# PSUM layout for the second message round: block counts over four banks of ps4, second-norm products moved to psA

A Trainium2 kernel in raw Bass, reviewed for correctness before it was run.

## The reference

~~~python
import numpy as np
import jax
import jax.numpy as jnp
def _softmax(x, axis=-1):
    return jax.nn.softmax(x, axis=axis)
def _gelu(x):
    return jax.nn.gelu(x, approximate=True)
def _silu(x):
    return jax.nn.silu(x)
def _sigmoid(x):
    return jax.nn.sigmoid(x)
def _layernorm(x, axis=-1, eps=1e-05):
    m = jnp.mean(x, axis=axis, keepdims=True)
    v = jnp.var(x, axis=axis, keepdims=True)
    return (x - m) / jnp.sqrt(v + eps)
def _scatter_add(tgt, idx, src, axis=0):
    return tgt.at[idx].add(src)
def _segment_sum(src, seg, n):
    return jax.ops.segment_sum(src, seg, n)
kernel_name = 'mk_gnn_resnorm_d4_gnn_r16_2a0c18'
def setup_inputs(seed: int=0):
    np.random.seed(seed)
    _w = jnp.asarray
    def _rec_inputs():
        import jax
        import jax.numpy as jnp
        _gk = jax.random.key(seed)
        x = -0.0003713 + 1 * jax.random.normal(jax.random.fold_in(_gk, 1), (6250, 128), jnp.float32)
        src = jax.random.randint(jax.random.fold_in(_gk, 2), (100000,), 0, 6250, jnp.int32)
        dst = jax.random.randint(jax.random.fold_in(_gk, 3), (100000,), 0, 6250, jnp.int32)
        _o = jnp.argsort(dst, stable=True)
        src = src[_o]
        dst = dst[_o]
        edge_attr_16 = 0.000254156 + 0.999948 * jax.random.normal(jax.random.fold_in(_gk, 13), (100000, 16), jnp.float32)
        edge_type_8 = jax.random.randint(jax.random.fold_in(_gk, 15), (100000,), 0, 8, jnp.int32)
        edge_weight = jax.random.uniform(jax.random.fold_in(_gk, 16), (100000,), jnp.float32, 0.0, 1)
        return (x, src, dst, edge_attr_16, edge_type_8, edge_weight)
    x, src, dst, edge_attr_16, edge_type_8, edge_weight = _rec_inputs()
    def _L0_gnn_setup():
        import jax, jax.numpy as jnp
        import numpy as np
        N_NODES = 6250
        N_EDGES = 50000
        D_IN = 128
        D_OUT = 128
        E_DIM = 16
        key = jax.random.key(seed)
        k1, k2, k3, k4, k5 = jax.random.split(key, 5)
        x = jax.random.normal(k1, (N_NODES, D_IN), dtype=jnp.float32)
        edge_index = jax.random.randint(k2, (2, N_EDGES), 0, N_NODES, dtype=jnp.int64)
        edge_attr = jax.random.normal(k3, (N_EDGES, E_DIM), dtype=jnp.float32)
        W = jax.random.uniform(k4, (D_IN, D_OUT), dtype=jnp.float32, minval=-1.0, maxval=1.0) * float(np.sqrt(6.0 / (D_IN + D_OUT)))
        edge_w = jax.random.uniform(k5, (E_DIM, D_OUT), dtype=jnp.float32, minval=-1.0, maxval=1.0) * float(np.sqrt(6.0 / (E_DIM + D_OUT)))
        b = jnp.zeros((D_OUT,), dtype=jnp.float32)
        return {'x': x, 'edge_index': edge_index, 'edge_attr': edge_attr, 'W': W, 'edge_w': edge_w, 'b': b}
    _L0_gnn_all = _L0_gnn_setup()
    _L0_gnn_in = {k: v for k, v in _L0_gnn_all.items() if k in ('W', 'edge_w', 'b')}
    del _L0_gnn_all
    def _L1_gnn_setup():
        import jax, jax.numpy as jnp
        import numpy as np
        N_NODES = 3125
        N_EDGES = 50000
        N_RELS = 8
        IN_FEATS = 128
        OUT_FEATS = 128
        key = jax.random.key(seed)
        k = jax.random.split(key, 7)
        stdv = 1.0 / np.sqrt(IN_FEATS)
        return {'h': jax.random.normal(k[0], (N_NODES, IN_FEATS), dtype=jnp.float32), 'edge_norm': jax.random.uniform(k[1], (N_EDGES,), dtype=jnp.float32), 'edge_types': jax.random.randint(k[2], (N_EDGES,), 0, N_RELS, dtype=jnp.int32), 'src': jax.random.randint(k[3], (N_EDGES,), 0, N_NODES, dtype=jnp.int32), 'dst': jax.random.randint(k[4], (N_EDGES,), 0, N_NODES, dtype=jnp.int32), 'weight': jax.random.uniform(k[5], (N_RELS, IN_FEATS, OUT_FEATS), jnp.float32, -stdv, stdv), 'bias': jax.random.uniform(k[6], (OUT_FEATS,), jnp.float32, -stdv, stdv)}
    _L1_gnn_all = _L1_gnn_setup()
    _L1_gnn_in = {k: v for k, v in _L1_gnn_all.items() if k in ('weight', 'bias')}
    del _L1_gnn_all
    def _L2_gnn_setup():
        import jax, jax.numpy as jnp
        import numpy as np
        N_NODES = 3125
        N_EDGES = 50000
        IN_CH = 128
        OUT_CH = 128
        MLP_HID = 64
        key = jax.random.key(seed)
        ks = jax.random.split(key, 8)
        x = jax.random.normal(ks[0], (N_NODES, IN_CH), dtype=jnp.float32)
        edge_index = jax.random.randint(ks[1], (2, N_EDGES), 0, N_NODES, dtype=jnp.int64)
        s1 = 1.0 / np.sqrt(2 * IN_CH)
        mlp_w1 = jax.random.uniform(ks[2], (2 * IN_CH, MLP_HID), jnp.float32, -s1, s1)
        mlp_b1 = jax.random.uniform(ks[3], (MLP_HID,), jnp.float32, -s1, s1)
        s2 = 1.0 / np.sqrt(MLP_HID)
        mlp_w2 = jax.random.uniform(ks[4], (MLP_HID, 1), jnp.float32, -s2, s2)
        mlp_b2 = jax.random.uniform(ks[5], (1,), jnp.float32, -s2, s2)
        s3 = 1.0 / np.sqrt(IN_CH)
        conv_w = jax.random.uniform(ks[6], (IN_CH, OUT_CH), jnp.float32, -s3, s3)
        conv_b = jnp.zeros((OUT_CH,), jnp.float32)
        return {'x': x, 'edge_index': edge_index, 'mlp_w1': mlp_w1, 'mlp_b1': mlp_b1, 'mlp_w2': mlp_w2, 'mlp_b2': mlp_b2, 'conv_w': conv_w, 'conv_b': conv_b}
    _L2_gnn_all = _L2_gnn_setup()
    _L2_gnn_in = {k: v for k, v in _L2_gnn_all.items() if k in ('mlp_w1', 'mlp_b1', 'mlp_w2', 'mlp_b2', 'conv_w', 'conv_b')}
    del _L2_gnn_all
    def _L3_gnn_setup():
        import jax, jax.numpy as jnp
        import numpy as np
        N_NODES = 3125
        N_EDGES = 37500
        HIDDEN = 128
        N_LAYERS = 4
        key = jax.random.key(seed)
        ks = jax.random.split(key, 6)
        x = jax.random.normal(ks[0], (N_NODES, HIDDEN), dtype=jnp.float32)
        edge_index = jax.random.randint(ks[1], (2, N_EDGES), 0, N_NODES, dtype=jnp.int64)
        batch = jax.random.randint(ks[2], (N_NODES,), 0, 64, dtype=jnp.int64)
        scale = 1.0 / np.sqrt(HIDDEN)
        W1 = jax.random.normal(ks[3], (N_LAYERS, HIDDEN, HIDDEN), dtype=jnp.float32) * scale
        b1 = jnp.zeros((N_LAYERS, HIDDEN), dtype=jnp.float32)
        W2 = jax.random.normal(ks[4], (N_LAYERS, HIDDEN, HIDDEN), dtype=jnp.float32) * scale
        b2 = jnp.zeros((N_LAYERS, HIDDEN), dtype=jnp.float32)
        return {'x': x, 'edge_index': edge_index, 'batch': batch, 'W1': W1, 'b1': b1, 'W2': W2, 'b2': b2}
    _L3_gnn_all = _L3_gnn_setup()
    _L3_gnn_in = {k: v for k, v in _L3_gnn_all.items() if k in ('W1', 'b1', 'W2', 'b2')}
    del _L3_gnn_all
    return {'x': x, 'src': src, 'dst': dst, 'edge_attr_16': edge_attr_16, 'edge_type_8': edge_type_8, 'edge_weight': edge_weight, 'L0_gnn_W': _L0_gnn_in['W'], 'L0_gnn_edge_w': _L0_gnn_in['edge_w'], 'L0_gnn_b': _L0_gnn_in['b'], 'L1_gnn_weight': _L1_gnn_in['weight'], 'L1_gnn_bias': _L1_gnn_in['bias'], 'L2_gnn_mlp_w1': _L2_gnn_in['mlp_w1'], 'L2_gnn_mlp_b1': _L2_gnn_in['mlp_b1'], 'L2_gnn_mlp_w2': _L2_gnn_in['mlp_w2'], 'L2_gnn_mlp_b2': _L2_gnn_in['mlp_b2'], 'L2_gnn_conv_w': _L2_gnn_in['conv_w'], 'L2_gnn_conv_b': _L2_gnn_in['conv_b'], 'L3_gnn_W1': _L3_gnn_in['W1'], 'L3_gnn_b1': _L3_gnn_in['b1'], 'L3_gnn_W2': _L3_gnn_in['W2'], 'L3_gnn_b2': _L3_gnn_in['b2']}
def reference(x, src, dst, edge_attr_16, edge_type_8, edge_weight, L0_gnn_W, L0_gnn_edge_w, L0_gnn_b, L1_gnn_weight, L1_gnn_bias, L2_gnn_mlp_w1, L2_gnn_mlp_b1, L2_gnn_mlp_w2, L2_gnn_mlp_b2, L2_gnn_conv_w, L2_gnn_conv_b, L3_gnn_W1, L3_gnn_b1, L3_gnn_W2, L3_gnn_b2):
    import jax
    import jax.numpy as jnp
    def _L0_gnn_ref(x, edge_index, edge_attr, W, edge_w, b):
        import jax, jax.numpy as jnp
        import numpy as np
        N_NODES = 6250
        N_EDGES = 50000
        D_IN = 128
        D_OUT = 128
        E_DIM = 16
        src, dst = (edge_index[0], edge_index[1])
        xw = x @ W
        ew = edge_attr @ edge_w
        msg = xw[src] * ew
        out = jax.ops.segment_sum(msg, dst, num_segments=x.shape[0])
        out = out + b
        return out
    def _L1_gnn_ref(h, edge_norm, edge_types, src, dst, weight, bias):
        import jax, jax.numpy as jnp
        import numpy as np
        N_NODES = 3125
        N_EDGES = 50000
        N_RELS = 8
        IN_FEATS = 128
        OUT_FEATS = 128
        ht = jnp.einsum('ni,rio->nro', h, weight)
        msg = ht[src, edge_types] * edge_norm[:, None]
        out = jax.ops.segment_sum(msg, dst, num_segments=h.shape[0])
        out = out + bias
        return jax.nn.relu(out)
    def _L2_gnn_ref(x, edge_index, mlp_w1, mlp_b1, mlp_w2, mlp_b2, conv_w, conv_b):
        import jax, jax.numpy as jnp
        import numpy as np
        N_NODES = 3125
        N_EDGES = 50000
        IN_CH = 128
        OUT_CH = 128
        MLP_HID = 64
        n = x.shape[0]
        row, col = (edge_index[0], edge_index[1])
        edge_feat = jnp.concatenate([x[row], x[col]], axis=-1)
        h = jax.nn.gelu(edge_feat @ mlp_w1 + mlp_b1, approximate=False)
        edge_weight = jax.nn.sigmoid(h @ mlp_w2 + mlp_b2)[:, 0]
        loop = jnp.arange(n, dtype=row.dtype)
        row_f = jnp.concatenate([row, loop])
        col_f = jnp.concatenate([col, loop])
        ew_f = jnp.concatenate([edge_weight, jnp.ones((n,), x.dtype)])
        deg = jax.ops.segment_sum(ew_f, col_f, num_segments=n)
        dinv = jnp.where(deg > 0, jax.lax.rsqrt(deg), 0.0)
        norm = dinv[row_f] * ew_f * dinv[col_f]
        xt = x @ conv_w
        msg = xt[row_f] * norm[:, None]
        out = jax.ops.segment_sum(msg, col_f, num_segments=n)
        return out + conv_b
    def _L3_gnn_ref(x, edge_index, batch, W1, b1, W2, b2):
        import jax, jax.numpy as jnp
        import numpy as np
        N_NODES = 3125
        N_EDGES = 37500
        HIDDEN = 128
        N_LAYERS = 4
        src = edge_index[0]
        dst = edge_index[1]
        n = x.shape[0]
        for l in range(N_LAYERS):
            agg = jax.ops.segment_sum(x[src], dst, num_segments=n)
            h = x + agg
            h = jnp.maximum(h @ W1[l] + b1[l], 0.0)
            x = h @ W2[l] + b2[l]
        return x
    edge_index = jnp.stack([src, dst])
    batch0 = jnp.zeros((6250,), jnp.int32)
    x = _layernorm(x + _L0_gnn_ref(x, edge_index, edge_attr_16, L0_gnn_W, L0_gnn_edge_w, L0_gnn_b), axis=-1)
    x = _layernorm(x + _L1_gnn_ref(x, edge_weight, edge_type_8, src, dst, L1_gnn_weight, L1_gnn_bias), axis=-1)
    x = _layernorm(x + _L2_gnn_ref(x, edge_index, L2_gnn_mlp_w1, L2_gnn_mlp_b1, L2_gnn_mlp_w2, L2_gnn_mlp_b2, L2_gnn_conv_w, L2_gnn_conv_b), axis=-1)
    x = _layernorm(x + _L3_gnn_ref(x, edge_index, batch0, L3_gnn_W1, L3_gnn_b1, L3_gnn_W2, L3_gnn_b2), axis=-1)
    return x
_drawn_inputs = setup_inputs
def setup_inputs(seed=0):
    import zlib
    import numpy as np
    out = dict(_drawn_inputs(seed))
    spreads = {'L0_gnn_b': (0.0, 0.1),
     'L2_gnn_conv_b': (0.0, 0.1),
     'L3_gnn_b1': (0.0, 0.434),
     'L3_gnn_b2': (0.0, 0.312)}
    factors = {'edge_weight': 3.364,
     'L2_gnn_mlp_w1': 5.55,
     'L2_gnn_mlp_b1': 50.428,
     'L2_gnn_mlp_w2': 6.833}
    for name, (base, spread) in spreads.items():
        noise = np.random.default_rng([zlib.crc32(name.encode()), seed]).standard_normal(out[name].shape)
        drawn = base * np.exp(spread * noise) if base else spread * noise
        out[name] = jnp.asarray(drawn.astype(out[name].dtype))
    for name, factor in factors.items():
        out[name] = (out[name] * factor).astype(out[name].dtype)
    return out
~~~

## The kernel before

This version passed the check below.

Parts that the change does not touch are left out, as marked.

~~~python
from contextlib import ExitStack
import concourse.bass as bass
from concourse import mybir
F32 = mybir.dt.float32
I32 = mybir.dt.int32
F16 = mybir.dt.float16
BF16 = mybir.dt.bfloat16
ALU = mybir.AluOpType
ACT = mybir.ActivationFunctionType
AXX = mybir.AxisListType.X
P = 128
D = 128
HID = 64
EDIM = 16
RELS = 8
LAYERS = 4
TPG = 8
GE = TPG * P
EPS = 1e-5
TB = 32
KS = 4
BT = 5
BE = BT * P
EXACT = 256
NS = 7
NEAR = 2
BODY = 2 * NS
HB = 16
FIRST = 2.0 ** 10
LOW = 2.0 ** 12
EXPONENT = 0x7F800000
def gnn_program(nc, x, src, dst, edge_attr, edge_type, edge_weight, W0, edge_w, b0, W1r, bias1,
                mlp_w1, mlp_b1, mlp_w2, mlp_b2, conv_w, conv_b, L3W1, L3b1, L3W2, L3b2, out):
    N = x.shape[0]
    E = src.shape[0]
    NG = -(-E // GE)
    NIT = NG // 2
    FULL = E // GE
    TAIL = E - FULL * GE
    TAILP = TAIL // TPG
    NBODY = NG // BODY
    HALFB = BODY // 2
    NB = -(-N // P)
    NPAD = NB * P
    CB = 7
    NCH = NB // CB
    CW = CB * P
    LASTROWS = N - (NB - 1) * P
    MAXBASE = NPAD - P
    NT = NPAD // TB
    SG = -(-NB // KS)
    BN = SG * TB
    TS = KS * BN
    NCB = 14
    CC = NCB * TB
    NCI = NT // (2 * NCB)
    XW = BT * KS * P + BT * BN + TS + 2 * TPG * HID + TPG * D + RELS * D
    assert NG == 2 * NIT and NG == FULL + 1 and TAIL % TPG == 0 and NB == CB * NCH
    assert NT == 4 * NIT and NT == 2 * NCB * NCI and E >= BE and NG == BODY * NBODY and NPAD <= HB * HB * TB
    with ExitStack() as ctx:
        def sb(name, shape, dt=F32):
            return ctx.enter_context(nc.sbuf_tensor(name, shape, dt))
        def sem(name):
            return ctx.enter_context(nc.semaphore(name))
        def sem2(name):
            return [sem(f"{name}{b}") for b in range(2)]
        def scratch(name, shape, dt=F32):
            return nc.dram_tensor(name, shape, dt, kind="Internal").ap()
# ... lines 69 to 82 left out
        X = big[:, 2 * NPAD:3 * NPAD]
# ... lines 84 to 86 left out
        WS = TPG * (HID + D)
# ... lines 88 to 91 left out
        MW = (GE + TPG * NB) // 2
# ... lines 93 to 109 left out
        HC = NG * TPG // 2
# ... lines 111 to 185 left out
        WA = sb("WA", [P, D])
        WB = sb("WB", [P, D])
# ... lines 188 to 197 left out
        RSRC, RDST, RTYP, RWGT = range(4)
# ... lines 199 to 202 left out
        psS = [ctx.enter_context(nc.psum_tensor(f"psS{b}", [P, 512], F32)) for b in range(2)]
        psA = ctx.enter_context(nc.psum_tensor("psA", [P, 1024], F32))
        ps4 = ctx.enter_context(nc.psum_tensor("ps4", [P, 2048], F32))
# ... lines 206 to 251 left out
        USES = NG // NS
# ... lines 253 to 307 left out
        NF = phase("nf", 6, "dma")
        LAST = LAYERS - 1
# ... lines 310 to 322 left out
        l_stored = sem("l_stored")
        def pass_waits(eng):
            eng.sem_inc(s_gate, 1)
        def as_row(v):
# ... lines 327 to 338 left out
        HALVES = ((0, 4), (4, CB))
        def own_group(c):
            return 8 + 12 * c
        def window(base, w):
            if isinstance(w, int) and w == 0:
                return bass.ds(base, P)
            at = nc.s_assert_within(base + w * P, 0, MAXBASE, skip_runtime_bounds_check_because=
                                    "more than one window only from base 0")
            return bass.ds(at, P)
        def window_count(eng):
            return (eng.value_load(nwini[0:1, 0:1], min_val=1, max_val=NB),
                    eng.value_load(nwini[0:1, 1:2], min_val=0, max_val=NB - 1))
        def turned(b):
            return ps4[:, b * 512:(b + 1) * 512].bitcast(BF16)
        def group_of(body, n):
            return n % 2, body * HALFB + n // 2, n % NS, body * (BODY // NS) + n // NS
        def bank(k):
            return ps4[:, 1024 + (k % 2) * 512:1024 + (k % 2) * 512 + BN]
        def blocks(ap):
            return ap.rearrange("p (b f) -> p b f", f=D)
        def low_sums(r):
            return psA[:, r * 512:r * 512 + CC]
        def hidden_sums(c, lo, hi):
            return psA[:, lo:hi] if c % 2 == 0 else psS[lo // 512][:, 0:hi - lo]
        def final_sums(c):
            return ps4[:, c % 2 * 1024:(c % 2 + 1) * 1024]
        def own_sums(c):
            return ps4[:, c % 2 * 1024:c % 2 * 1024 + CW]
        SCALE = 11
        def scale_step(l, k):
            return l * SCALE + k
        def dense_flag(eng):
            return eng.value_load(densei[0:1, 0:1], min_val=0, max_val=1)
        R1N, R2N = 0, NIT
        NSTEP = 2 * NIT
        ALLW = 16 * (TPG + 10)
# ... lines 375 to 381 left out
        def _(sp):
# ... lines 383 to 394 left out
            for c in range(NCH):
                sp.wait_ge(N0["ev"], c + 1)
                sp.dma_start(xw_rows[c * CW:(c + 1) * CW, :].rearrange("(b p) f -> p b f", p=P), blocks(msg[:, c % 2, 0:CW])
                             ).then_inc(s_rows[c % 2], 16)
# ... lines 399 to 409 left out
            def next_attr(b, it, g, parts):
                sp.wait_ge(s_attrp[b], it + 1)
                pass_waits(sp)
                load_attr(b, g, parts)
            def load_keys(u, m):
# ... lines 415 to 417 left out
            def keys_step(b, n):
                sp.wait_ge(b_oh[b], n + 2)
                pass_waits(sp)
                load_keys(b, n * 2 + 2 + b)
            def block_stored(b, n):
                sp.wait_ge(b_dma[b], n * 16 + 16)
                sp.sem_inc(b_free[b], 1)
            def block_traffic(n0, attrs):
# ... lines 426 to 453 left out
            def load_window(b, base, w, q):
                sp.wait_ge(m_exp[b], q + 1)
                pass_waits(sp)
                sp.dma_start(bwin[:, b, :], b3_rows[window(base, w), :]).then_inc(m_bwin[b], 16)
            def window_base(it, b):
                return sp.value_load(basei[0:1, bass.ds(it * 2 + b, 1)], min_val=0, max_val=MAXBASE)
            def keep_rows(k, g, rows):
                sp.wait_ge(m_weighed, g + 3)
                pass_waits(sp)
                sp.dma_start(xg_rows[rows, :].rearrange("p (j f) -> p j f", f=D), wide[k][:, :, HID:]).then_inc(w_back[k], 16)
            def load_sources(b, g):
                sp.dma_start(draft[b][:, 0:GE], srcq_list[g, :].broadcast_to([P, GE])).then_inc(s_side[b], 16)
            def keep_marks(b, pair, rows):
                sp.wait_ge(e_ohT[b], pair + 1)
                pass_waits(sp)
                sp.dma_start(marks_rows[rows, :], draft[b]).then_inc(s_rows[b], 16)
            with sp.If(more > 0):
                with sp.Fori(0, NBODY) as body:
                    for n in range(BODY):
# ... lines 473 to 480 left out
                        sp.wait_ge(s_rows[b], marks_kept(b, pair))
                        pass_waits(sp)
            with sp.If(more < 1):
                for g in range(2):
# ... lines 485 to 498 left out
            for b in range(2):
                sp.wait_ge(s_rows[b], marks_kept(b, NIT - 1))
                sp.wait_ge(m_h[b], NIT * nwin + 1)
            pass_waits(sp)
            def fetch_back(g):
                k = g % NS
                if g >= NS:
                    sp.wait_ge(r_seg[(g - NS) % 2], (R2b.g0 + (g - NS) // 2 + 1) * nwin + 1)
                    pass_waits(sp)
                sp.dma_start(back[k], xg_rows[g * P:(g + 1) * P, :]).then_inc(w_back[k], 16)
                sp.dma_start(sources[k], marks_rows[g * P:(g + 1) * P, :]).then_inc(w_back[k], 16)
# ... lines 510 to 520 left out
            for u in range(2):
                sp.wait_ge(b_dma[u], 16 * NSTEP)
            pass_waits(sp)
            dense = dense_flag(sp)
            def load_half(i, r):
# ... lines 526 to 530 left out
            def next_half(i, r, turn):
                sp.wait_ge(a_done[r], turn + 1)
                pass_waits(sp)
                load_half(i, r)
            with sp.If(dense > 0):
# ... lines 536 to 562 left out
        def _(pool):
# ... lines 564 to 568 left out
            def gathers(it, idx_ready, gathered, table):
                for b in range(2):
                    pool.wait_ge(idx_ready[b], it + 1)
                    pass_waits(pool)
                    for j in range(TPG):
                        pool.indirect_dma_start(G[:, b, j * D:(j + 1) * D], None, table[:, :],
# ... lines 575 to 600 left out
            for g in range(NG):
                if g >= NEAR:
                    pool.wait_ge(r_seg[(g - NEAR) % 2], nwin * (R1.g0 + (g - NEAR) // 2 + 1) + 1)
                    pass_waits(pool)
                gather_group(g, ht_rows, reli, slots)
            zero_acc(n_st, 2 * NCH)
            pool.wait_ge(N2["dma"], 48 * NCH)
            for g in range(NG):
                if g >= NS:
                    pool.wait_ge(w_back[g % NS], wide_kept(g // NS - 1))
                if g >= NEAR:
                    pool.wait_ge(m_h[(g - NEAR) % 2], nwin * ((g - NEAR) // 2) + 2)
                    pass_waits(pool)
                for j in range(TPG):
                    pool.indirect_dma_start(wide[g % NS][:, j, :], None, axt_rows[:, :],
# ... lines 616 to 639 left out
            with pool.Fori(0, LAST) as l:
                gathered_layer(l)
                for c in range(NCH):
                    pool.wait_ge(l_xo, l * NCH + c + 1)
                    pass_waits(pool)
                    pool.dma_start(x_rows.rearrange("(b p) f -> p b f", p=P)[:, c * CB:(c + 1) * CB, :],
                                   blocks(l3stage[c % 2][:, :])).then_inc(l_dma, 16)
# ... lines 647 to 655 left out
        def _(act):
# ... lines 657 to 665 left out
            def setup_turn(c):
                act.wait_ge(N0["t2"], c + 1)
                act.copy(setupT[c % 2][:, :], psA[:, 0:CW]).then_inc(N0["xT"], 1)
            def setup_store(c):
                act.wait_ge(N0["tb"], c + 1)
                if c >= 2:
                    act.wait_ge(s_rows[c % 2], 16 * (c // 2))
                act.copy(msg[:, c % 2, 0:CW], ps4[:, 1024:1024 + CW]).then_inc(N0["ev"], 1)
            setup_turn(0)
            loads = [(W1s[:, :, :], W1r.rearrange("r i o -> i r o")),
# ... lines 676 to 682 left out
                setup_turn(c)
                setup_store(c - 1)
            setup_store(NCH - 1)
            for o, i in loads:
                act.dma_start(o, i).then_inc(c_tail, 16)
            act.wait_ge(s_plan, 1)
            nwin, more = window_count(act)
            def stage_idx(b, it, free, count, idx_ready, lists):
                act.wait_ge(free[b], count + 1)
                pass_waits(act)
                act.copy(idx[:, b, :], lists[:, bass.ds(it * (2 * TPG) + b * TPG, TPG)]).then_inc(idx_ready[b], 1)
            def index_round(R, lists, l=0):
                with act.Fori(0, NIT) as it:
                    for b in range(2):
                        stage_idx(b, it, r_seg, (l * NIT + it + R.g0) * nwin, m_idx, lists)
            def block_stage(u, n, bank=bank):
                m = n * 2 + u
                act.wait_ge(b_free[u], n + 1)
                for k in range(KS):
                    act.wait_ge(b_bank, m * KS + 2 * KS + k + 1)
                    act.copy(Astage[:, u, :, k, :], bank(k).rearrange("p (s n) -> p s n", n=TB)).then_inc(b_ev, 1)
                act.wait_ge(b_ev, m * KS + KS + 2)
                pass_waits(act)
                act.dma_start(A_rows[bass.ds(m, 1), :, :].rearrange("a p c -> (a p) c"),
                              Astage[:, u, :, :, :].rearrange("p s k n -> p (s k n)")).then_inc(b_dma[u], 16)
            def squares(p, c):
                act.wait_ge(n_dv, c * p["steps"] + (p["dv0"] + p["centred"]))
                act.activation(sq[:, :], y[:, :], ACT.Square).then_inc(n_sq, 1)
            def root(p, c):
                act.wait_ge(n_dv, c * p["steps"] + (p["dv0"] + p["varied"]))
                act.activation(stat[:, 2, :], stat[:, 1, :], ACT.Sqrt).then_inc(n_sq, 1)
            def keep(p, c):
                act.wait_ge(n_xn, c + p["xn0"] + 1)
                pass_waits(act)
                act.copy(X[:, bass.ds(c * CW, CW)], xn[:, :]).then_inc(n_xs, 1)
            def norm_steps(p, c):
                squares(p, c)
                root(p, c)
                keep(p, c)
            def stage_acc(p, c):
                act.copy(stT[:, :], acc[:, bass.ds(c * CW, CW)]).then_inc(n_st, 1)
            def transposed(p, c):
                act.wait_ge(p["t2"], c + 1)
                act.copy(xTs[:, :], turned_chunk(p)).then_inc(p["xT"], 1)
            def summed(R):
                for b in range(2):
                    act.wait_ge(r_acc[b], (R.g0 + NIT) * nwin + 1)
            def turned_attr(b, it):
                act.wait_ge(s_attrp[b], it + 1)
                act.copy(attrT[:, b, :], psA[:, 0:P]).then_inc(s_attrT[b], 1)
            ht = ht_rows.rearrange("(b p r) f -> b p (r f)", p=P, r=RELS)
            def relation_store(c, k, serial):
# ... lines 735 to 737 left out
                if not serial and before:
                    act.wait_ge(done, 16 * before)
                act.copy(stage, ps4[:, 1024:2048]).then_inc(N1["eva"], 1)
                act.wait_ge(N1["eva"], n + 2)
                pass_waits(act)
                act.dma_start(ht[bass.ds(n, 1)].rearrange("a p n -> (a p) n"), stage).then_inc(done, 16)
                if serial:
                    act.wait_ge(done, before * 16 + 16)
# ... lines 746 to 775 left out
                with act.Fori(0, NCH) as c:
                    whole_n1(c, True)
            with act.If(more < 1):
                for b in range(2):
                    turned_attr(b, 0)
                for g in range(NG):
                    if g + 2 < NG:
                        turned_attr(g % 2, g // 2 + 1)
                    block_stage(g % 2, g // 2 + R1N, bank0)
                    early_n1(g)
                summed(R0)
                whole_n1(NCH - 1, False)
            def evacuate_products(c, h):
                lo, hi = HALVES[h]
                act.wait_ge(N2["tb"], c * 2 + h + 1)
                rows = ps4[:, 0:(hi - lo) * 256].rearrange("p (b n) -> p b n", n=256)
                act.copy(bstage[:, lo:hi, 0, :], rows[:, :, HID:2 * HID])
                act.copy(xtstage[:, lo:hi, :], rows[:, :, 2 * HID:]).then_inc(N2["eva2"], 1)
            def store_products(c):
                act.wait_ge(N2["ev"], c * 2 + 3)
                act.wait_ge(N2["eva2"], c * 2 + 3)
                pass_waits(act)
                rows_c = axt_rows.rearrange("(b p) f -> p b f", p=P)[:, bass.ds(c * CB, CB), :]
                act.dma_start(rows_c[:, :, 0:HID], astage).then_inc(N2["dma"], 16)
                act.dma_start(rows_c[:, :, HID:], xtstage).then_inc(N2["dma"], 16)
                act.dma_start(b3_rows.rearrange("(b p) f -> p b f", p=P)[:, bass.ds(c * CB, CB), :],
                              bstage.rearrange("p b k f -> p b (k f)")).then_inc(N2["dma"], 16)
            def early_n2(g):
                c, e = early(g)
                if e == 0:
                    act.wait_ge(r_acc[0], R1.g0 + last_group(c) // 2 + 2)
# ... lines 807 to 818 left out
                    evacuate_products(c, 0)
                elif e == 7:
                    evacuate_products(c, 1)
                elif e == 9:
                    store_products(c)
            def whole_n2(c):
                stage_acc(N2, c)
                norm_steps(N2, c)
                transposed(N2, c)
                for h in range(2):
                    evacuate_products(c, h)
                store_products(c)
            with act.If(more > 0):
                with act.Fori(0, NIT) as it:
                    for b in range(2):
                        block_stage(b, it + R2N)
                summed(R1)
                with act.Fori(0, NCH) as c:
                    whole_n2(c)
                    act.wait_ge(N2["dma"], c * 48 + 48)
            with act.If(more < 1):
                for g in range(NG):
                    block_stage(g % 2, g // 2 + R2N)
                    early_n2(g)
                summed(R1)
                act.wait_ge(N2["dma"], 48 * (NCH - 1))
                whole_n2(NCH - 1)
            def turned_onehots(b, q):
                act.wait_ge(m_tp[b], q + 2)
                act.copy(ohT[:, b, :], turned(b)).then_inc(m_ohT[b], 1)
            def gelus(b, pair, count):
                act.wait_ge(m_h[b], count + 1)
                act.activation(hid[:, b, :], hid[:, b, :], ACT.Gelu).then_inc(m_gelu[b], 1)
            def halves(b, pair):
                act.wait_ge(m_dot[b], pair * 2 + 2)
                act.activation(tanhz[:, b, :], zed[:, b, :], ACT.Tanh, bias=mb2r[:, :], scale=0.5).then_inc(m_tanh[b], 1)
            def weigh_rows(b, k, g):
                act.wait_ge(m_e3, g * 4 + 1)
# ... lines 857 to 881 left out
            act.wait_ge(d_t, 1)
            act.activation(droot[:, :], ps4[:, 0:NB], ACT.Sqrt, bias=onec[:, :]).then_inc(d_sq, 1)
            def scale_rows(g):
                b, k = g % 2, g % NS
# ... lines 886 to 891 left out
            def turned_back(c):
                act.wait_ge(N3["t2"], c + 1)
                act.copy(acc[:, c * CW:(c + 1) * CW], own_sums(c)).then_inc(N3["eva"], 1)
            def store_rows(c):
                act.wait_ge(n_xn, c + N3["xn0"] + 1)
# ... lines 897 to 933 left out
            LASTC = NCH - 1
# ... lines 935 to 952 left out
            def layer(l, last):
                act.dma_start(WA[:, :], L3W1[bass.ds(l, 1)].rearrange("a i o -> (a i) o")).then_inc(l_w, 16)
                act.dma_start(WB[:, :], L3W2[bass.ds(l, 1)].rearrange("a i o -> (a i) o")).then_inc(l_w, 16)
                act.dma_start(l3b2r[:, :], L3b2[bass.ds(l, 1), :].broadcast_to([P, D])).then_inc(l_w, 16)
                act.dma_start(l3b1c[:, :], L3b1[bass.ds(l, 1), :].rearrange("a f -> f a")).then_inc(l_w, 16)
                act.dma_start(l3b2c[:, :], L3b2[bass.ds(l, 1), :].rearrange("a f -> f a")).then_inc(l_w, 16)
                with act.If(dense < 1):
                    index_round(R3, srci, l)
# ... lines 961 to 990 left out
                act.wait_ge(l_scale, scale_step(l, SCALE))
                pass_waits(act)
            with act.Fori(0, LAST) as l:
                layer(l, False)
            layer(LAST, True)
        @block.tensor
        def _(pe):
# ... lines 998 to 1016 left out
            def setup_products(c):
                pe.wait_ge(N0["xT"], c + 1)
                if c:
                    pe.wait_ge(N0["ev"], c)
                else:
                    pe.wait_ge(s_wload, 16)
# ... lines 1023 to 1074 left out
            def early_n1(g):
                c, e = early(g)
                if e == 0:
                    pe.wait_ge(N1["eva"], c * CB + 1)
                    turn_sums(N1, c)
                elif e == 4:
                    turn_x(N1, c)
                elif e is not None and 5 <= e < 5 + CB:
                    relation_rows(c, e - 5)
            def whole_n1(c):
                pe.wait_ge(N1["eva"], c * CB + 1)
                turn_sums(N1, c)
                turn_x(N1, c)
                for k in range(CB):
                    relation_rows(c, k)
            def products(c, h):
                lo, hi = HALVES[h]
                if h == 0:
                    pe.wait_ge(N2["xT"], c + 1)
                pe.wait_ge(N2["ev"], c * 2 + h + 1)
                pe.wait_ge(N2["eva2"], c * 2 + h + 1)
                for k in range(lo, hi):
                    m = pe.matmul(ps4[:, (k - lo) * 256:(k - lo + 1) * 256], xTs[:, k * P:(k + 1) * P], W2s[:, :],
                                  start=True, stop=True)
                m.then_inc(N2["tb"], 1)
            def early_n2(g):
                c, e = early(g)
                if e == 0:
                    turn_sums(N2, c)
                elif e == 4:
                    turn_x(N2, c)
                elif e == 5:
                    products(c, 0)
                elif e == 7:
                    products(c, 1)
            def whole_n2(c):
                turn_sums(N2, c)
                turn_x(N2, c)
                for h in range(2):
                    products(c, h)
            def window_sums(rows, b, q, marks=(onehot[:, 0, :], onehot[:, 1, :])):
                pe.wait_ge(r_oh[b], q + 1)
                pe.wait_ge(r_acc[b], q + 1)
                for j in range(TPG):
                    m = pe.matmul(psS[b][:, 0:P], rows[b][:, j * P:(j + 1) * P], marks[b][:, j * P:(j + 1) * P],
                                  start=(j == 0), stop=(j == TPG - 1))
                m.then_inc(r_seg[b], 1)
            def segment_sums(rows, b, q0, marks=(onehot[:, 0, :], onehot[:, 1, :])):
                window_sums(rows, b, q0, marks)
                with pe.If(more > 0):
                    with pe.Fori(1, more + 1) as w:
                        window_sums(rows, b, q0 + w, marks)
            def both(slot):
                return [slot, slot]
            def plain_round(R, l=0):
                with pe.Fori(0, NIT) as it:
                    for b in range(2):
                        pe.wait_ge(R.gathered[b], (l * NIT + it + R.d0) * (16 * TPG) + 16 * TPG)
                        segment_sums([G[:, 0, :], G[:, 1, :]], b, (l * NIT + it + R.g0) * nwin)
            def block_counts(u, n, bank=bank):
                m = n * 2 + u
                pe.wait_ge(b_oh[u], n + 2)
                for k in range(KS):
                    pe.wait_ge(b_ev, m * KS + k + 1)
                    for j in range(BT):
                        mm = pe.matmul(bank(k), ohS[:, u, (j * KS + k) * P:(j * KS + k + 1) * P],
                                       ohB[:, u, j * BN:(j + 1) * BN], start=(j == 0), stop=(j == BT - 1))
                    mm.then_inc(b_bank, 1)
            pe.sem_inc(b_bank, 2 * KS)
            for b in range(2):
                pe.sem_inc(a_done[b], 1)
                pe.sem_inc(r_seg[b], 1)
                pe.sem_inc(m_tp[b], 1)
                pe.sem_inc(e_spread[b], 1)
                pe.sem_inc(m_exp[b], 1)
            def banks_free(it, b):
                pe.wait_ge(b_ev, (it * 2 + b) * KS + 2)
            def turn_attr(b, it):
                pe.wait_ge(s_side[b], it * 16 + 16)
                pe.transpose(psA[:, 0:P], attr[:, b, :], ident[:, :]).then_inc(s_attrp[b], 1)
            def edge_factors(b, it):
                pe.wait_ge(s_attrT[b], it + 1)
                for h in range(2):
                    m = pe.matmul(ps4[:, h * 512:(h + 1) * 512], attrT[:, b, :],
# ... lines 1159 to 1183 left out
            with pe.If(more < 1):
# ... lines 1185 to 1194 left out
                        turn_attr(b, it + 1)
                    window_sums([msg[:, 0, :], msg[:, 1, :]], b, it)
                    if g + 2 < NG:
                        pe.wait_ge(s_attrT[b], it + 2)
                    block_counts(b, it + R1N, bank0)
                    early_n1(g)
                whole_n1(NCH - 1)
            pe.wait_ge(b_ev, 2 * NIT * KS + 2)
            pe.wait_ge(N1["eva"], NCH * CB + 1)
            with pe.If(more > 0):
                with pe.Fori(0, NBODY) as body:
                    for n in range(BODY):
                        b, it = n % 2, body * HALFB + n // 2
                        pe.wait_ge(r_land[n % NS], landed(R1, body, n))
                        segment_sums(both(slots[n % NS]), b, (it + R1.g0) * nwin)
                        block_counts(b, it + R2N)
                with pe.Fori(0, NCH) as c:
                    whole_n2(c)
            with pe.If(more < 1):
                for g in range(NG):
                    b, it = g % 2, g // 2
                    pe.wait_ge(r_land[g % NS], landed(R1, 0, g))
                    window_sums(both(slots[g % NS]), b, it + R1.g0)
                    block_counts(b, it + R2N)
                    early_n2(g)
                whole_n2(NCH - 1)
            pe.wait_ge(b_ev, 4 * NIT * KS + 2)
            pe.wait_ge(N2["ev"], 2 * NCH + 1)
            pe.wait_ge(N2["eva2"], 2 * NCH + 1)
            pe.wait_ge(s_ident, 2)
            def turn(b, made):
                pe.wait_ge(m_oh[b], made + 1)
                for j in range(TPG):
                    m = pe.transpose(turned(b)[:, j * P:(j + 1) * P], ohN[:, b, j * P:(j + 1) * P], identh[:, :])
                m.then_inc(m_tp[b], 1)
            def expand(b, q):
                pe.wait_ge(m_ohT[b], q + 1)
                pe.wait_ge(m_bwin[b], 16 * q + 16)
                pe.wait_ge(m_h[b], q + 1)
# ... lines 1234 to 1322 left out
            def layer(l, last):
                with pe.If(dense < 1):
                    plain_round(R3, l)
                    for b in range(2):
                        pe.wait_ge(r_acc[b], (l * NIT + NIT + R3.g0) * nwin + 1)
                    pass_waits(pe)
                with pe.If(dense > 0):
                    with pe.Fori(0, NCI) as i:
# ... lines 1331 to 1340 left out
                    for r in range(2):
                        pe.wait_ge(a_add[r], (l * NCI + NCI) * 2 + 1)
                    pass_waits(pe)
                pe.wait_ge(l_w, l * 80 + 80)
                pass_waits(pe)
                def hidden(c):
                    for lo, hi in ((0, 512), (512, CW)):
# ... lines 1348 to 1350 left out
                if not last:
                    pe.wait_ge(l_scale, scale_step(l, 1))
                    pe.matmul(ps4[:, CW:CW + 1], absA[:, :], mxa[:, 2 * NCI:], start=True, stop=True).then_inc(l_scale, 1)
                    pe.wait_ge(l_scale, scale_step(l, 3))
                    pe.matmul(ps4[:, CW:CW + 1], absB[:, :], bound[:, 0:1], start=True, stop=True).then_inc(l_scale, 1)
                hidden(1)
                if not last:
                    pe.wait_ge(l_scale, scale_step(l, 9))
                    pe.matmul(ps4[:, 1024 + CW:2048], ones[:, :], diag[:, :], start=True, stop=True).then_inc(l_scale, 1)
                    pe.wait_ge(l_scale, scale_step(l, SCALE))
                for c in range(NCH):
# ... lines 1362 to 1381 left out
                pe.wait_ge(l_xo, l * NCH + NCH)
                pass_waits(pe)
            with pe.Fori(0, LAST) as l:
                layer(l, False)
            layer(LAST, True)
        @block.vector
        def _(dve):
# ... lines 1389 to 1489 left out
            HSH = HB.bit_length() - 1
# ... lines 1491 to 1558 left out
            def block_onehots(u, n):
                dve.wait_ge(b_keys[u], n * 16 + 16)
                dve.scalar_tensor_tensor(kk[:, u, :], keys[:, u, :, 2], iota[:, bass.ds(n * 2 + u, 1)], keys[:, u, :, 1],
                                         ALU.is_equal, ALU.mult).then_inc(b_kk, 1)
                dve.wait_ge(b_bank, n * (2 * KS) + (u + 1) * KS)
                for j in range(BT):
                    dve.tensor_scalar(ohS[:, u, j * KS * P:(j + 1) * KS * P], iotaS[:, :], keys[:, u, j, 0:1], None, ALU.is_equal)
                dve.wait_ge(b_kk, n * 2 + u + 1)
                for j in range(BT):
                    last = dve.tensor_scalar(ohB[:, u, j * BN:(j + 1) * BN], iotaB[:, :], kk[:, u, j:j + 1], None, ALU.is_equal)
                last.then_inc(b_oh[u], 1)
            def add_group(R, it, n):
                b = n % 2
# ... lines 1572 to 1576 left out
            def ring_round(R, weights, n0, messages):
                with dve.Fori(0, NBODY) as it:
# ... lines 1579 to 1586 left out
                    for n in range(BODY):
# ... lines 1588 to 1592 left out
                        if messages:
                            dve.wait_ge(r_land[n % NS], landed(R, it, n))
                            dve.wait_ge(s_ew[b], pair + 1)
                            dve.tensor_tensor(msg[:, b, :], slots[n % NS], ps4[:, 0:GE], ALU.mult).then_inc(s_msg[b], 1)
                        if n:
                            finish(n - 1)
                    finish(BODY - 1)
            def plain_groups(R, weights, n0, messages, then):
# ... lines 1601 to 1607 left out
                for g in range(NG):
# ... lines 1609 to 1613 left out
                    if messages:
                        dve.wait_ge(r_land[g % NS], landed(R, 0, g))
                        dve.wait_ge(s_ew[b], it + 1)
                        dve.tensor_tensor(msg[:, b, :], slots[g % NS], ps4[:, 0:GE], ALU.mult).then_inc(s_msg[b], 1)
                    if g:
                        finish(g - 1)
# ... lines 1620 to 1696 left out
                with dve.Fori(0, NCH) as c:
                    whole_n1(c)
            with dve.If(more < 1):
                plain_groups(R0, None, R1N, True, early_n1)
                whole_n1(NCH - 1)
            def second_norm(c):
                step, k = stepper(N2, c)
                dve.wait_ge(N2["t1"], c + 1)
                step(dve.tensor_tensor(blocks(y[:, :]), blocks(turned_chunk(N2)), spread(b1r[:, :]), ALU.add))
                step(dve.scalar_tensor_tensor(y[:, :], y[:, :], 0.0, chunk(X, c), ALU.max, ALU.add))
                centre(N2, step, k)
            def evacuate_rows(c, h):
                lo, hi = HALVES[h]
                q = c * 2 + h
                dve.wait_ge(N2["eva2"], q + 2)
                rows = ps4[:, 0:(hi - lo) * 256].rearrange("p (b n) -> p b n", n=256)
                b1, b2, b3 = (bstage[:, lo:hi, k, :] for k in range(3))
                rest = brest[:, lo:hi, :]
                dve.tensor_tensor(astage[:, lo:hi, :], rows[:, :, 0:HID],
                                  mb1r[:, :].unsqueeze(1).broadcast_to([P, hi - lo, HID]), ALU.add)
                dve.tensor_tensor(rest, rows[:, :, HID:2 * HID], b1, ALU.subtract).then_inc(N2["b3"], 1)
                dve.wait_ge(N2["b3"], q * 2 + 1)
                dve.tensor_copy(b2, rest).then_inc(N2["b3"], 1)
                dve.wait_ge(N2["b3"], q * 2 + 2)
                dve.tensor_tensor(b3, rest, b2, ALU.subtract).then_inc(N2["ev"], 1)
            def early_n2(g):
                c, e = early(g)
                if e == 1:
                    second_norm(c)
                elif e == 2:
                    spread_of(N2, c)
# ... lines 1728 to 1759 left out
            def compare16(b, base, w, it):
                dve.tensor_tensor(tiles(ohN[:, b, :]), iota[:, window(base, w)].unsqueeze(1).broadcast_to([P, TPG, P]),
                                  columns(dstf, it, b), ALU.is_equal).then_inc(m_oh[b], 1)
            def add_expanded(b, q, rows):
                dve.wait_ge(m_exp[b], q + 2)
                h = hid[:, b, :].rearrange("p (j n) -> p j n", n=HID)
                dve.tensor_tensor(h, h if rows is None else rows[:, :, 0:HID],
                                  psA[:, b * 512:b * 512 + TPG * HID].rearrange("p (j n) -> p j n", n=HID), ALU.add).then_inc(m_h[b], 1)
            def add_degrees(b, base, w, q, q0):
                last_add(m_dacc, b, w, q, q0)
# ... lines 1770 to 1918 left out
            for u in range(2):
                dve.wait_ge(b_free[u], NSTEP + 1)
            third_norm(NCH - 1)
            rest_of(0)
# ... lines 1923 to 1933 left out
            def layer(l, last):
# ... lines 1935 to 1939 left out
                if not last:
                    dve.wait_ge(l_w, l * 80 + 80)
                    pass_waits(dve)
                    for magnitude, v in ((absA[:, :], WA[:, :]), (absB[:, :], WB[:, :]),
                                         (absb[:, 0:1], l3b1c[:, :]), (absb[:, 1:2], l3b2c[:, :])):
# ... lines 1945 to 1970 left out
                dve.wait_ge(l_max, (l + 1) * (2 * NCI))
                pass_waits(dve)
                def scaled(ins, k):
                    ins.then_inc(l_scale, 1)
# ... lines 1975 to 1989 left out
                for c in range(NCH):
# ... lines 1991 to 1993 left out
                    dve.wait_ge(l_stored, lc + (0 if c else 1))
                    dve.tensor_tensor(stage, blocks(ps4[:, 0:CW]), spread(l3b2r[:, :]), ALU.add).then_inc(l_xo, 1)
                    dve.wait_ge(l_xo, lc + 1)
                    split(stage, c, lc)
                dve.wait_ge(l_acc, l * NCH + NCH)
                pass_waits(dve)
            with dve.Fori(0, LAST) as l:
                layer(l, False)
            layer(LAST, True)
_INS = ['x', 'src', 'dst', 'edge_attr_16', 'edge_type_8', 'edge_weight', 'L0_gnn_W', 'L0_gnn_edge_w', 'L0_gnn_b',
        'L1_gnn_weight', 'L1_gnn_bias', 'L2_gnn_mlp_w1', 'L2_gnn_mlp_b1', 'L2_gnn_mlp_w2', 'L2_gnn_mlp_b2',
        'L2_gnn_conv_w', 'L2_gnn_conv_b', 'L3_gnn_W1', 'L3_gnn_b1', 'L3_gnn_W2', 'L3_gnn_b2']
_OUTS = [((6250, 128), 'float32')]
def kernel(**inputs):
# ... lines 2008 to 2013 left out
    for name in _INS:
        a = _np.ascontiguousarray(inputs[name])
        arrays[f"in_{name}_dram"] = a
        args.append(nc.dram_tensor(f"in_{name}_dram", a.shape, _mybir.dt.from_np(a.dtype), kind="ExternalInput").ap())
    for i, (shape, dtype) in enumerate(_OUTS):
        dt = _mybir.dt.from_np(_np.dtype(dtype))
        args.append(nc.dram_tensor(f"out_{i}_dram", shape, dt, kind="ExternalOutput").ap())
# ... lines 2021 to 2025 left out
~~~

## The change

During round R1 each block of adjacency counts should fill all four banks of `ps4`, so that ScalarE can evacuate it with one copy instead of four and PE and ScalarE exchange one semaphore step per block. The second-norm products, which held the first two banks of `ps4`, move into `psA` beside the transposed chunks. A new wait, `products_read`, keeps the next chunk's transposes off `psA` until the previous products have been read. Round R0 keeps the two-bank `block_counts` and `block_stage` with `bank0`.

~~~diff
--- before.py
+++ after.py
@@ -352,9 +352,11 @@
             return ps4[:, b * 512:(b + 1) * 512].bitcast(BF16)
         def group_of(body, n):
             return n % 2, body * HALFB + n // 2, n % NS, body * (BODY // NS) + n // NS
         def bank(k):
-            return ps4[:, 1024 + (k % 2) * 512:1024 + (k % 2) * 512 + BN]
+            return ps4[:, k * 512:k * 512 + BN]
+        def product_rows(lo, hi):
+            return psA[:, 0:(hi - lo) * 256].rearrange("p (b n) -> p b n", n=256)
         def blocks(ap):
             return ap.rearrange("p (b f) -> p b f", f=D)
         def low_sums(r):
             return psA[:, r * 512:r * 512 + CC]
@@ -694,14 +696,25 @@
             def index_round(R, lists, l=0):
                 with act.Fori(0, NIT) as it:
                     for b in range(2):
                         stage_idx(b, it, r_seg, (l * NIT + it + R.g0) * nwin, m_idx, lists)
-            def block_stage(u, n, bank=bank):
+            def block_stage(u, n, bank):
                 m = n * 2 + u
                 act.wait_ge(b_free[u], n + 1)
                 for k in range(KS):
                     act.wait_ge(b_bank, m * KS + 2 * KS + k + 1)
                     act.copy(Astage[:, u, :, k, :], bank(k).rearrange("p (s n) -> p s n", n=TB)).then_inc(b_ev, 1)
+                act.wait_ge(b_ev, m * KS + KS + 2)
+                pass_waits(act)
+                act.dma_start(A_rows[bass.ds(m, 1), :, :].rearrange("a p c -> (a p) c"),
+                              Astage[:, u, :, :, :].rearrange("p s k n -> p (s k n)")).then_inc(b_dma[u], 16)
+            def whole_block(u, n):
+                m = n * 2 + u
+                act.wait_ge(b_free[u], n + 1)
+                act.wait_ge(b_bank, m * KS + 3 * KS)
+                act.copy(Astage[:, u, :, :, :].rearrange("p s k n -> p k s n"),
+                         ps4[:, :].rearrange("p (k c) -> p k c", k=KS)[:, :, 0:BN].rearrange("p k (s n) -> p k s n", n=TB)
+                         ).then_inc(b_ev, KS)
                 act.wait_ge(b_ev, m * KS + KS + 2)
                 pass_waits(act)
                 act.dma_start(A_rows[bass.ds(m, 1), :, :].rearrange("a p c -> (a p) c"),
                               Astage[:, u, :, :, :].rearrange("p s k n -> p (s k n)")).then_inc(b_dma[u], 16)
@@ -787,9 +800,9 @@
                 whole_n1(NCH - 1, False)
             def evacuate_products(c, h):
                 lo, hi = HALVES[h]
                 act.wait_ge(N2["tb"], c * 2 + h + 1)
-                rows = ps4[:, 0:(hi - lo) * 256].rearrange("p (b n) -> p b n", n=256)
+                rows = product_rows(lo, hi)
                 act.copy(bstage[:, lo:hi, 0, :], rows[:, :, HID:2 * HID])
                 act.copy(xtstage[:, lo:hi, :], rows[:, :, 2 * HID:]).then_inc(N2["eva2"], 1)
             def store_products(c):
                 act.wait_ge(N2["ev"], c * 2 + 3)
@@ -830,16 +843,16 @@
                 store_products(c)
             with act.If(more > 0):
                 with act.Fori(0, NIT) as it:
                     for b in range(2):
-                        block_stage(b, it + R2N)
+                        whole_block(b, it + R2N)
                 summed(R1)
                 with act.Fori(0, NCH) as c:
                     whole_n2(c)
                     act.wait_ge(N2["dma"], c * 48 + 48)
             with act.If(more < 1):
                 for g in range(NG):
-                    block_stage(g % 2, g // 2 + R2N)
+                    whole_block(g % 2, g // 2 + R2N)
                     early_n2(g)
                 summed(R1)
                 act.wait_ge(N2["dma"], 48 * (NCH - 1))
                 whole_n2(NCH - 1)
@@ -1086,29 +1099,34 @@
                 turn_sums(N1, c)
                 turn_x(N1, c)
                 for k in range(CB):
                     relation_rows(c, k)
+            def products_read(c):
+                pe.wait_ge(N2["ev"], c * 2 + 1)
+                pe.wait_ge(N2["eva2"], c * 2 + 1)
             def products(c, h):
                 lo, hi = HALVES[h]
                 if h == 0:
                     pe.wait_ge(N2["xT"], c + 1)
                 pe.wait_ge(N2["ev"], c * 2 + h + 1)
                 pe.wait_ge(N2["eva2"], c * 2 + h + 1)
                 for k in range(lo, hi):
-                    m = pe.matmul(ps4[:, (k - lo) * 256:(k - lo + 1) * 256], xTs[:, k * P:(k + 1) * P], W2s[:, :],
+                    m = pe.matmul(product_rows(lo, hi)[:, k - lo, :], xTs[:, k * P:(k + 1) * P], W2s[:, :],
                                   start=True, stop=True)
                 m.then_inc(N2["tb"], 1)
             def early_n2(g):
                 c, e = early(g)
                 if e == 0:
+                    products_read(c)
                     turn_sums(N2, c)
                 elif e == 4:
                     turn_x(N2, c)
                 elif e == 5:
                     products(c, 0)
                 elif e == 7:
                     products(c, 1)
             def whole_n2(c):
+                products_read(c)
                 turn_sums(N2, c)
                 turn_x(N2, c)
                 for h in range(2):
                     products(c, h)
@@ -1130,17 +1148,26 @@
                 with pe.Fori(0, NIT) as it:
                     for b in range(2):
                         pe.wait_ge(R.gathered[b], (l * NIT + it + R.d0) * (16 * TPG) + 16 * TPG)
                         segment_sums([G[:, 0, :], G[:, 1, :]], b, (l * NIT + it + R.g0) * nwin)
-            def block_counts(u, n, bank=bank):
+            def block_counts(u, n, bank):
                 m = n * 2 + u
                 pe.wait_ge(b_oh[u], n + 2)
                 for k in range(KS):
                     pe.wait_ge(b_ev, m * KS + k + 1)
                     for j in range(BT):
                         mm = pe.matmul(bank(k), ohS[:, u, (j * KS + k) * P:(j * KS + k + 1) * P],
                                        ohB[:, u, j * BN:(j + 1) * BN], start=(j == 0), stop=(j == BT - 1))
                     mm.then_inc(b_bank, 1)
+            def block_counts4(u, n):
+                m = n * 2 + u
+                pe.wait_ge(b_oh[u], n + 2)
+                pe.wait_ge(b_ev, m * KS + 2)
+                for k in range(KS):
+                    for j in range(BT):
+                        mm = pe.matmul(bank(k), ohS[:, u, (j * KS + k) * P:(j * KS + k + 1) * P],
+                                       ohB[:, u, j * BN:(j + 1) * BN], start=(j == 0), stop=(j == BT - 1))
+                mm.then_inc(b_bank, KS)
             pe.sem_inc(b_bank, 2 * KS)
             for b in range(2):
                 pe.sem_inc(a_done[b], 1)
                 pe.sem_inc(r_seg[b], 1)
@@ -1206,17 +1233,17 @@
                     for n in range(BODY):
                         b, it = n % 2, body * HALFB + n // 2
                         pe.wait_ge(r_land[n % NS], landed(R1, body, n))
                         segment_sums(both(slots[n % NS]), b, (it + R1.g0) * nwin)
-                        block_counts(b, it + R2N)
+                        block_counts4(b, it + R2N)
                 with pe.Fori(0, NCH) as c:
                     whole_n2(c)
             with pe.If(more < 1):
                 for g in range(NG):
                     b, it = g % 2, g // 2
                     pe.wait_ge(r_land[g % NS], landed(R1, 0, g))
                     window_sums(both(slots[g % NS]), b, it + R1.g0)
-                    block_counts(b, it + R2N)
+                    block_counts4(b, it + R2N)
                     early_n2(g)
                 whole_n2(NCH - 1)
             pe.wait_ge(b_ev, 4 * NIT * KS + 2)
             pe.wait_ge(N2["ev"], 2 * NCH + 1)
@@ -1708,9 +1735,9 @@
             def evacuate_rows(c, h):
                 lo, hi = HALVES[h]
                 q = c * 2 + h
                 dve.wait_ge(N2["eva2"], q + 2)
-                rows = ps4[:, 0:(hi - lo) * 256].rearrange("p (b n) -> p b n", n=256)
+                rows = product_rows(lo, hi)
                 b1, b2, b3 = (bstage[:, lo:hi, k, :] for k in range(3))
                 rest = brest[:, lo:hi, :]
                 dve.tensor_tensor(astage[:, lo:hi, :], rows[:, :, 0:HID],
                                   mb1r[:, :].unsqueeze(1).broadcast_to([P, hi - lo, HID]), ALU.add)
~~~

## The check

The check is the build for the chip, then a run in the instruction-level simulator with its race detector on. The run must end, and the outputs must be finite and agree with the reference within bounds. The ways it can end:

A. it passes
B. a data race: two accesses to the same memory (SBUF, PSUM or DRAM) that nothing orders, a PSUM bank conflict among them
C. a semaphore race: a wait that different increments can meet, or an increment or clear that is not ordered with a wait and can change what the wait sees
D. deadlock or hang: instructions wait on each other for ever, whether the build finds the cycle, the simulator stops, or the run times out
E. NaN or inf turns up in an output or on the way
F. wrong values: finite, but they differ from the reference by more than the check allows
G. a read of memory that was never written or still holds another tile's data, or an access out of bounds
H. the build refuses the kernel: no space, an operand or instruction that the hardware rules do not allow, or a check of the builder such as low-precision accumulation
I. the chip stops the program with an error

## The review, before the run

Sizes: NG=98, NIT=49, KS=4, BN=13·32=416, CW=896, NCH=7. `bank(k)` takes 416 of the 512 columns in each bank of `ps4`. `product_rows` spans at most 4·256=1024 columns of `psA`. No matmul output crosses a bank.

**psA, now shared by transposes and products (most at risk).**
- `store_products` expects `c * 2 + 3` after 2c+2 halves, so `N2["ev"]` and `N2["eva2"]` start at 1.
- `products_read(c)` waits for `c * 2 + 1` on both. That means 2c halves read, which is every earlier chunk, by ScalarE and by VectorE. `turn_sums(N2, c)` follows it in both `early_n2` and `whole_n2`.
- `products(c, 0)` overwrites the transposed x. It waits `pe.wait_ge(N2["xT"], c + 1)`, which ScalarE's copy out of `turned_chunk(p)` increments.
- VectorE reads the transposed sums earlier still, in the chain that produces X.
- `products(c, 1)` waits for 2c+2, so half 0 has been read by both engines.
- ScalarE and VectorE do not read the same product bank together, because `evacuate_rows` waits `N2["eva2"], q + 2`.
- The location of `turned_chunk(N2)` is not shown. It cannot be in `ps4`, whose four banks `block_counts4` now fills on every group, and the added wait fits `psA`.

**ps4 at the edges of R1.**
- Banks 0 and 1 were last read by VectorE in `msg = slots * ps4[:, 0:GE]`. PE consumes `msg` in R0's `window_sums`, so it has already waited for that product; the wait line itself is among the omitted lines.
- Banks 2 and 3 are covered by `pe.wait_ge(N1["eva"], NCH * CB + 1)`.
- R0's counts are covered by `b_ev >= 2*NIT*KS+2`.
- After R1, `turned(b)` reuses banks 0 and 1 behind `b_ev >= 4*NIT*KS+2`. `psA` is reused behind both product waits for `2 * NCH + 1`.

**Counts.**
- `b_ev` starts at 2. `block_counts4` waits for m·4+2, which is every earlier block evacuated. The first R1 block has m=98 and needs 394=2+98·4.
- `b_bank` starts at 8. `whole_block` waits for m·4+12, which is block m complete.
- VectorE's `n * (2 * KS) + (u + 1) * KS` equals m·4+4, so block m−2 has finished before `ohS[:, u]` is rewritten. Steps of four land exactly on all three thresholds.
- The increment sits on the last matmul of the block. PE completes in order, and `products` already relies on one increment covering several banks.

**Deadlock.**
- The old code already needed block m−1 fully evacuated by k=1, so starting later adds no new direction of dependency.
- The new wait at e==0 of chunk c+1 needs chunk c's second half, which PE issued at e==7. VectorE and ScalarE need only earlier PE groups to read it.
- The last chunk runs after the loop on every engine.

**The wide copy.**
- Source and destination are both [128, 4, 13, 32], three free dimensions. Source steps are 512, 32, 1; destination steps are 32, 128, 1. The destination address for (s, k, n) matches the four old copies.
- It reads only the 416 written columns per bank.
- The Trainium skill's page "Advanced Engine Details and Errata" allows one instruction to read several PSUM banks, and existing copies already span two.

**Accumulation.** Each bank holds one count group at a time, with `start=(j == 0)`. Products are single `start=True` matmuls, so clearing written-bits in a shared bank does no harm. Arithmetic and dtypes are unchanged.

**Least trust: build rules.**
- `then_inc(b_ev, KS)` and `mm.then_inc(b_bank, KS)` put an increment of 4 on compute instructions. The main page of the Trainium skill lists compute increments as 1. `pe.sem_inc(b_bank, 2 * KS)` already adds 8 through a standalone instruction, and nothing shown refuses 4.
- `block_counts` and `block_stage` lost their default `bank`. Every visible R0 call passes `bank0`, but the `more > 0` calls are among the omitted lines.

Chances: A 0.82, B 0.05, C 0.02, D 0.03, E 0.005, F 0.015, G 0.01, H 0.045, I 0.005.
Forecast: A.

## The result

The version passed the check. It also gave the right result on a Trainium2 chip.

## Why

The version passed in the simulator with its race detector on, and it gave the right result on the chip. Each risky place below is closed by a count or a program order in the code. No run with a guard removed is shown, so the effect of each slip named here is reasoned and not run.

**Products and transposes in `psA`.** `turn_sums(N2, c)` and `products(c, h)` now share these banks. `N2["ev"]` and `N2["eva2"]` must begin at 1, since `store_products` waits for `c * 2 + 3` after 2c+2 halves. `products_read(c)` waits for `c * 2 + 1` on both, which is all 2c halves of earlier chunks read by VectorE and by ScalarE. It stands before `turn_sums` in both `early_n2` and `whole_n2`.

Without it, the waits inside `products` would come too late, because the transposes of the next chunk are written earlier. An omitted wait of `turn_sums` on ScalarE's `stage_acc`, which in `whole_n2` follows the previous chunk's `store_products`, might still order them. A wait on `N2["eva2"]` alone would cover ScalarE's reads and leave VectorE's `evacuate_rows` open, unless an omitted line of `turn_sums` orders it.

**Inside one chunk.** `products(c, 0)` overwrites the transposed x, and `pe.wait_ge(N2["xT"], c + 1)` waits for the ScalarE copy that reads it. `products(c, 1)` waits for 2c+2 on both semaphores, so half 0 has been read twice. The two readers take turns through `dve.wait_ge(N2["eva2"], q + 2)`.

**All users moved together.** The writer and both readers call `product_rows`. It spans 1024 or 768 columns from column 0, and each 256-column output stays inside one 512-column bank. A reader left on `ps4` would have read block counts or older data, because `block_counts4` writes 416 columns of each of the four banks on every group and the products are no longer written there.

**`ps4` between blocks.** `pe.wait_ge(b_ev, m * KS + 2)` admits block m only when all m earlier blocks have been copied out. The first R1 block has m = 98 and needs 394 = 2 + 98·4. After the last block, m = 195, the total is 2 + 196·4 = 786, which is exactly `4 * NIT * KS + 2`.

**Steps of four.** `b_bank` starts at 8 from `pe.sem_inc(b_bank, 2 * KS)`. `whole_block` waits for 4m+12, which is 8 plus m+1 blocks of four. VectorE waits for `n * (2 * KS) + (u + 1) * KS`, which is 4m+4, so block m−2 is done before its `ohS[:, u]` is rewritten.

The increment hangs on the last matmul of the block. The Trainium skill's page "TensorE: Matmul & The Clock Gate" says that matmuls end in program order, so this one increment covers all twenty. Had the increment stayed 1, the wait for 4m+12 would never have been met.

**The wide copy.** The source view cuts 2048 columns into four of 512 and keeps 416 of each. Both sides are [128, 4, 13, 32], with `k` before `s` on each. Keeping the destination in its stored `s k` order would have mixed the blocks, or failed on shape.

**No cycle of waits.** On PE, `block_counts4` of group g stands before `early_n2(g)`, and ScalarE keeps the same order with `whole_block`. PE's block g+1 waits for ScalarE's copy of block g. In ScalarE's order that copy follows the work of group g−1 and earlier, whose PE products were issued earlier. Part of VectorE's share in that order lies in omitted lines.

The evidence does not show the body of `turn_sums`, the place of `turned_chunk(N2)` or the `more > 0` calls of round R0. It also does not show which of the two `more` branches the inputs drove.

## On a chip

The simulator's race detector counts a PSUM bank conflict as a race and reported none; a run on the chip is separate evidence. The skill's page "PSUM — Partial Sum Buffer" says that hardware does not arbitrate bank collisions: the run goes to its end and reports an error, and colliding reads mostly get wrong data. Here the chip gave the right result, which covers this version on the inputs run and nothing wider.

## The review in hindsight

The forecast was right. The deciding step was the count for the shared `psA`: "`products_read(c)` waits for `c * 2 + 1` on both. That means 2c halves read, which is every earlier chunk, by ScalarE and by VectorE." It checked both readers and both places where the wait stands, then closed the reuse inside a chunk with `N2["xT"]` and 2c+2.

The second step was to put the new steps of four against all three thresholds, the unchanged VectorE wait among them, and find that 4m+4, 4m+12 and m·4+2 land on multiples of a block.

The place named least trusted, an increment of 4 on a compute instruction, was accepted by the build, the simulator and the chip. Setting it as a small chance rather than a fault was sound, since the skill's main page lists compute increments as 1 and the printed lines of the earlier version show, apart from DMAs, no increment above 1 except a standalone `sem_inc` of 8.

## What to carry to other kernels

When a buffer moves to banks that another stage already uses, list every reader on every engine, and check that the next writer waits for all of them before its first write, not only before its own stage. When several small semaphore steps become one larger step, work out each remaining wait on that semaphore, including those in code that did not change. One increment on the last matmul can stand for a whole group, because the Trainium skill says that matmuls complete in program order.
